# A change to a kernel

A Trainium2 kernel in raw Bass. Each change is traced through the code before it is run; then its result is given, and at the end why.

## The inputs

From the reference program:

~~~python
kernel_name = 'mk_decoder_preln_d4_seqx_r8_b6c9bd'
~~~

The reference program's inputs, by name, type and shape:

~~~text
x: float32 [16, 64, 256]
ctx_512: float32 [16, 64, 64]
L0_attn_Wq: float32 [192, 256]
L0_attn_Wk: float32 [192, 256]
L0_attn_Wv: float32 [384, 256]
L0_attn_Wb: float32 [6, 256]
L0_attn_Wa: float32 [6, 256]
L0_attn_A_log: float32 [6]
L0_attn_dt_bias: float32 [6]
L0_attn_conv_wq: float32 [192, 4]
L0_attn_conv_wk: float32 [192, 4]
L0_attn_conv_wv: float32 [384, 4]
L0_attn_Wg: float32 [384, 256]
L0_attn_norm_w: float32 [64]
L0_attn_Wo: float32 [256, 384]
L0_ffn_gate_w: float32 [256, 8]
L0_ffn_fc1_w: float32 [8, 256, 256]
L0_ffn_fc1_b: float32 [8, 256]
L0_ffn_fc2_w: float32 [8, 256, 256]
L0_ffn_fc2_b: float32 [8, 256]
L0_ffn_alpha: float32 [8]
L1_attn_Wa: float32 [64, 256]
L1_attn_ba: float32 [64]
L1_attn_Wb: float32 [64, 256]
L1_attn_bb: float32 [64]
L1_attn_Wout: float32 [256, 64]
L1_attn_bout: float32 [256]
L1_xattn_Wq: float32 [2048, 256]
L1_xattn_w_kc_q: float32 [16, 128, 192]
L1_xattn_w_kc_kv: float32 [16, 128, 64]
L1_xattn_W_qr: float32 [16, 192, 64]
L1_xattn_W_kr: float32 [16, 64, 64]
L1_xattn_Wo: float32 [256, 2048]
L1_ffn_Wg: float32 [8, 256, 256]
L1_ffn_Wu: float32 [8, 256, 256]
L1_ffn_Wd: float32 [8, 256, 256]
L1_ffn_Ga: float32 [2, 256, 64]
L1_ffn_Gb: float32 [2, 64, 256]
L1_ffn_Ua: float32 [2, 256, 64]
L1_ffn_Ub: float32 [2, 64, 256]
L1_ffn_Da: float32 [2, 256, 64]
L1_ffn_Db: float32 [2, 64, 256]
L1_ffn_Wr: float32 [256, 8]
L1_ffn_temperature: float32 [1]
L2_attn_Wq: float32 [16, 256, 16]
L2_attn_bq: float32 [16, 16]
L2_attn_Wk: float32 [16, 256, 16]
L2_attn_bk: float32 [16, 16]
L2_attn_Wv: float32 [16, 256, 16]
L2_attn_bv: float32 [16, 16]
L2_attn_Wo: float32 [256, 256]
L2_attn_bo: float32 [256]
L2_xattn_Wq: float32 [2048, 256]
L2_xattn_w_kc_q: float32 [16, 128, 192]
L2_xattn_w_kc_kv: float32 [16, 128, 64]
L2_xattn_W_qr: float32 [16, 192, 64]
L2_xattn_W_kr: float32 [16, 64, 64]
L2_xattn_Wo: float32 [256, 2048]
L2_ffn_weight: float32 [256, 256]
L2_ffn_scale: float32 [256]
L2_ffn_expert_masks: float32 [32, 256, 256]
L2_ffn_router_w: float32 [32, 256]
L3_attn_Wq_a: float32 [256, 192]
L3_attn_q_norm_w: float32 [192]
L3_attn_Wq_b: float32 [192, 3072]
L3_attn_Wk_rope: float32 [256, 64]
L3_attn_Wkv_a: float32 [256, 64]
L3_attn_kv_norm_w: float32 [64]
L3_attn_Wkv_b: float32 [64, 4096]
L3_attn_Wo: float32 [2048, 256]
L3_ffn_A: float32 [8, 64, 256]
L3_ffn_Bw: float32 [8, 256, 64]
L3_ffn_Wg: float32 [8, 256]
~~~

## The kernel

This version passes the check below. Parts that the changes do not touch are left out, as marked.

~~~python
from contextlib import ExitStack, contextmanager
import concourse.bass as bass
from concourse import mybir
P = 128
BATCH, SEQ, D = 16, 64, 256
TOK = BATCH * SEQ
NT = TOK // P
KC = D // P
BANK = 512
EPS_LN = 1e-5
ALU = mybir.AluOpType
ACT = mybir.ActivationFunctionType
# ... lines 13 to 20 left out
        self.tensor, self.cols, self.at = tensor, cols, 0
    def take(self, *dims, rows=P, dt=F32):
        n = 1
        for d in dims:
            n *= d
        words = n if dt == F32 or dt == U32 else (n + 1) // 2
        assert self.at + words <= self.cols, (self.at, words, self.cols)
        ap = self.tensor[0:rows, self.at:self.at + words]
        self.at += words
        if dt != F32:
            ap = ap.bitcast(dt)
        if len(dims) > 1:
            names = "abcde"[:len(dims)]
            ap = ap.rearrange("p (" + " ".join(names) + ") -> p " + " ".join(names),
                              **{c: d for c, d in zip(names[1:], dims[1:])})
        return ap
    def clear(self):
        self.at = 0
class Named:
    pass
class Kit:
    @contextmanager
    def stage(self, *names):
        nc = self.nc
        self.serial += 1
        named = {n: nc.alloc_semaphore(f"{n}_{self.serial}") for n in names}
        if self.former:
            nc.clear_and_free_semaphores(self.former)
        self.former = list(named.values())
        with nc.Block() as block:
            yield block, named
class Chain:
    def __init__(self, eng, sem):
        self.eng, self.sem, self.n = eng, sem, 0
    def step(self, ins):
        self.n += 1
        ins.then_inc(self.sem, 1)
        self.eng.wait_ge(self.sem, self.n)
    def add(self, ins):
        self.n += 1
        ins.then_inc(self.sem, 1)
    def settle(self):
        self.eng.wait_ge(self.sem, self.n)
def bc(ap, dim, n):
    lst = [list(p) for p in ap.ap]
    lst.insert(dim, [0, n])
    return bass.AP(tensor=ap.tensor, offset=ap.offset, ap=lst)
# ... lines 68 to 89 left out
def layernorm(k, eps=EPS_LN):
    nc, x, h, hT, ps = k.nc, k.x, k.h, k.hT, k.ps
    stats, mv, std, rstd = k.nstats, k.nmv, k.nstd, k.nrstd
    with k.stage("stats", "aggr", "veps", "std", "rstd", "normed", "turned", "hT") as (block, s):
# ... lines 94 to 109 left out
        def _(pe):
            for j in range(NT):
                pe.wait_ge(s["normed"], j + 1)
                for c in range(KC):
                    at = (j % 4) * P
                    last = nc.tensor.transpose(ps[:, (j // 4) * KC + c, at:at + P], h[:, j, c * P:(c + 1) * P], k.ident)
                last.then_inc(s["turned"], 1)
        @block.scalar
        def _(act):
            act.wait_ge(s["veps"], 1)
            nc.scalar.activation(std, std, ACT.Sqrt).then_inc(s["std"], 1)
            for half in range(2):
                act.wait_ge(s["turned"], 4 * half + 4)
                for c in range(KC):
                    nc.scalar.copy(hT[:, c, half * BANK:(half + 1) * BANK], ps[:, half * KC + c, :]).then_inc(s["hT"], 1)
# ... lines 125 to 156 left out
def norm_copy(k, s, act, i, banks):
    nc = k.nc
    act.wait_ge(s["n_turned"], i + 1)
    nc.scalar.copy(k.hT[:, :, 2 * i * P:(2 * i + 2) * P],
# ... lines 161 to 167 left out
def load_L1_attn(k, w, sem):
    d, eng = k.dram, k.nc.sync
    w.wab = w.region.take(KC, P)
    w.wout = w.region.take(D, rows=64)
    w.bias = w.region.take(2, rows=64)
    w.bout = w.region.take(D)
# ... lines 174 to 178 left out
def row_on_all(ap, n=P):
    return bass.AP(tensor=ap.tensor, offset=ap.offset, ap=[[0, n]] + [list(p) for p in ap.ap])
def stage_L1_attn(k, w):
    nc, ps = k.nc, k.ps
    k.work.clear()
    a = k.work.take(TOK, rows=64)
    b = k.work.take(TOK, rows=64)
    hs = k.work.take(TOK, rows=64)
    S = 64
    with k.stage("proj", "tanh", "cut", "scan", "out", "hb", "xh", "xs", *NORM_SEMS) as (block, s):
        @block.tensor
        def _(pe):
            pe.wait_ge(w.sem, w.loaded)
            for g in range(2):
                for half in range(2):
                    for c in range(KC):
                        last = nc.tensor.matmul(ps[0:S, 2 * g + half, :], w.wab[:, c, g * S:(g + 1) * S],
                                                k.hT[:, c, half * BANK:(half + 1) * BANK], start=c == 0, stop=c == KC - 1)
# ... lines 197 to 206 left out
        def _(act):
            act.wait_ge(w.sem, w.loaded)
# ... lines 209 to 214 left out
        def _(pool):
            pool.wait_ge(w.sem, w.loaded)
            nc.gpsimd.tensor_tensor(k.h, k.h, bc(w.bout, 1, NT), ALU.add).then_inc(s["hb"], 1)
            pool.wait_ge(s["hb"], 1)
            nc.gpsimd.tensor_tensor(k.x, k.x, k.h, ALU.add).then_inc(s["xh"], 1)
        @block.vector
        def _(dve):
            dve.wait_ge(s["tanh"], 1)
            nc.vector.memset(a.rearrange("p (b t) -> p b t", t=SEQ)[:, :, 0:1], 0.0).then_inc(s["cut"], 1)
            dve.wait_ge(s["cut"], 1)
            dve.wait_ge(s["tanh"], 2)
            nc.vector.tensor_tensor_scan(hs, a, b, 0.0, ALU.mult, ALU.add).then_inc(s["scan"], 1)
            dve.wait_ge(s["xh"], 1)
            for i in range(NT // 2):
                dve.wait_ge(s["out"], i + 1)
                nc.vector.tensor_tensor(k.x[:, 2 * i:2 * i + 2, :].rearrange("p a b -> p (a b)"),
                                        k.x[:, 2 * i:2 * i + 2, :].rearrange("p a b -> p (a b)"), ps[:, 4 + i, :],
                                        ALU.add).then_inc(s["xs"], 1)
                dve.wait_ge(s["xs"], i + 1)
                norm_front(k, s, dve, i)
                if i:
                    norm_back(k, s, dve, i - 1)
            norm_back(k, s, dve, NT // 2 - 1)
# ... lines 238 to 260 stand in the diff
    mx = k.work.take(2, 16)
    rs = k.work.take(2, 16)
# ... lines 263 to 273 stand in the diff
            def scores(u):
# ... lines 275 to 290 stand in the diff
                if u >= 1:
                    pe.wait_ge(s["copied"], 2 * u)
                for n in range(8):
                    last = nc.tensor.transpose(ps[:, 4 + n // 4, (n % 4) * P:(n % 4 + 1) * P],
                                               pr[:, u % 2, 2 * n:2 * n + 2, :].rearrange("p a t -> p (a t)"), k.ident)
                last.then_inc(s["turned"], 1)
            def weigh(u):
                j, ip = divmod(u, 2)
                pe.wait_ge(s["copied"], 2 * u + 2)
# ... lines 300 to 318 stand in the diff
                    weigh(u - 2)
            for i in range(NT // 2):
# ... lines 321 to 343 stand in the diff
                if u >= 2:
                    act.wait_ge(s["pv"], u - 1)
                for h in range(2):
                    nc.scalar.copy(pT[:, u % 2, 4 * h:4 * h + 4, :].rearrange("p a b -> p (a b)"), ps[:, 4 + h, :]).then_inc(s["copied"], 1)
                if u in ROOTS_AFTER:
                    for i in ROOTS_AFTER[u]:
                        norm_root(k, s, act, i)
            for i in range(NT // 2):
# ... lines 352 to 362 stand in the diff
                dve.wait_ge(s["scored"], u + 1)
                nc.vector.tensor_reduce(mx[:, u % 2, :], sc, AX.X, ALU.max).then_inc(s["maxed"], 1)
                dve.wait_ge(s["maxed"], u + 1)
                if u >= 2:
                    dve.wait_ge(s["turned"], u - 1)
                nc.vector.tensor_tensor(pr[:, u % 2, :, :], sc, bc(mx[:, u % 2, :], 2, SEQ), ALU.subtract).then_inc(s["centred"], 1)
            def finish(u):
                j, ip = divmod(u, 2)
                dve.wait_ge(s["pv"], u + 1)
                pv = pv_bank(u).rearrange("p (h d) -> p h d", d=9)
                nc.vector.reciprocal(rs[:, u % 2, :], pv[:, :, 8]).then_inc(s["rsum"], 1)
                dve.wait_ge(s["rsum"], u + 1)
                ob = o[:, u % 2, :]
                nc.vector.tensor_tensor(ob.rearrange("p (h d) -> p h d", d=8), pv[:, :, 0:8], bc(rs[:, u % 2, :], 2, 8),
                                        ALU.mult).then_inc(s["normed"], 1)
                dve.wait_ge(s["normed"], u + 1)
                xv = x[:, j, :].rearrange("p (c f) -> p c f", c=2)[:, :, 64 * ip:64 * ip + 64]
                nc.vector.tensor_tensor(xv, xv, ob.rearrange("p (c f) -> p c f", c=2), ALU.add).then_inc(s["added"], 1)
            def front(i):
                dve.wait_ge(s["added"], 4 * i + 4)
                norm_front(k, s, dve, i)
            for u in range(U + 1):
                if u < U:
# ... lines 386 to 390 left out
                if u == U - 1:
                    norm_back(k, s, dve, 0)
                    norm_back(k, s, dve, 1)
            finish(U - 1)
# ... lines 395 to 398 left out
class Latent:
    def __init__(self, room, more, kk, kvt, pm, turned_room):
# ... lines 401 to 403 left out
        self.ctxT = room.take(NH // 2, TOK)
# ... lines 405 to 410 left out
CORE_SEMS = ("narrowed", "q_proj", "q_ready", "scored", "maxed", "centred", "expd", "summed", "recip", "probs", "turned",
             "copied", "pv", "ctx", "out", "added", *NORM_SEMS)
def attend(k, block, s, t, key_rows, q_of, q_hooks, scale, causal=None, turn_banks=(2, 3)):
    nc, ps, x = k.nc, k.ps, k.x
    @block.tensor
    def _(pe):
        def scores(h):
            hh = h % 2
            if h >= 2:
                pe.wait_ge(s["centred"], h - 1)
# ... lines 421 to 423 left out
            r0, r1 = key_rows(h)
            for b in range(BATCH):
                tok, at = b * SEQ, (b // 2) * SEQ
                last = nc.tensor.matmul(ps[64 * (b % 2):64 * (b % 2) + 64, 4 + hh, at:at + SEQ],
                                        q_of(h)[:, tok:tok + SEQ], t.kk[r0:r1, tok:tok + SEQ],
                                        start=causal is None, stop=True, skip_group_check=causal is not None,
                                        tile_position=(r0, 64 * (b % 2)))
            last.then_inc(s["scored"], 1)
        def turn(h):
            pe.wait_ge(s["probs"], h + 1)
            gap = 1 if turn_banks[0] == turn_banks[1] else 2
            if h >= gap:
                pe.wait_ge(s["copied"], h + 1 - gap)
# ... lines 437 to 439 left out
            last.then_inc(s["turned"], 1)
        def weigh(u):
            pe.wait_ge(s["copied"], 2 * u + 2)
            if u:
                pe.wait_ge(s["ctx"], 4 * u)
            for n in range(8):
                jp, b = divmod(n, 2)
# ... lines 447 to 462 left out
        pe.wait_ge(s["centred"], NH)
        for j in range(NT):
            for u in range(NH // 2):
                last = nc.tensor.matmul(ps[:, (0, 1, 4, 5)[j // 2], (j % 2) * D:(j % 2 + 1) * D],
                                        t.ctxT[:, u, j * P:(j + 1) * P], t.pm[:, u, :],
# ... lines 468 to 474 left out
    def _(act):
        def copy_context(u, hh):
            act.wait_ge(s["pv"], u + 1)
            for jj in range(2):
                dst = t.ctxT[64 * hh:64 * hh + 64, u, :].rearrange("p (a j b q) -> p a j b q", j=2, b=2, q=SEQ)[:, :, jj]
                src = ps[64 * jj:64 * jj + 64, 6:8, :].rearrange("p c (a b e q) -> p (c a) b e q", a=2, b=2, e=2)[:, :, :, hh]
                nc.scalar.copy(dst, src).then_inc(s["ctx"], 1)
        for h in range(NH + 7):
# ... lines 483 to 488 left out
            if 4 <= h < NH + 4:
                g = h - 4
                act.wait_ge(s["turned"], g + 1)
                if g >= 4:
                    act.wait_ge(s["pv"], g // 2 - 1)
                nc.scalar.copy(t.pT[:, (g // 2) % 2, g % 2, :, :].rearrange("p a b -> p (a b)"), ps[:, turn_banks[g % 2], :]).then_inc(s["copied"], 1)
            if 2 <= h < NH + 2:
                g = h - 2
                act.wait_ge(s["centred"], g + 1)
                nc.scalar.activation(t.pr[:, g % 3, :, :], t.pr[:, g % 3, :, :], ACT.Exp, scale=scale).then_inc(s["expd"], 1)
        norm_scalar_part(k, s, act, (6, 7))
    @block.vector
    def _(dve):
        def normalise(dve, g):
            pr = t.pr[:, g % 3, :, :]
            sm, rs = t.sm[:, g % 2, :], t.rs[:, g % 2, :]
            dve.wait_ge(s["expd"], g + 1)
# ... lines 506 to 509 left out
            nc.vector.tensor_tensor(pr, pr, bc(rs, 2, SEQ), ALU.mult).then_inc(s["probs"], 1)
        for h in range(NH + 2):
# ... lines 512 to 519 left out
            dve.wait_ge(s["scored"], g + 1)
            nc.vector.tensor_reduce(mx, sc, AX.X, ALU.max).then_inc(s["maxed"], 1)
            dve.wait_ge(s["maxed"], g + 1)
            if g >= 3:
                dve.wait_ge(s["turned"], g - 2)
            nc.vector.tensor_tensor(pr, sc, bc(mx, 2, SEQ), ALU.subtract).then_inc(s["centred"], 1)
# ... lines 526 to 536 left out
    d, eng = k.dram, k.nc.sync
# ... lines 538 to 567 left out
def fold_cross(k, w, t, c1, nf, qf):
    nc, ps = k.nc, k.ps
# ... lines 570 to 573 left out
    with k.stage("vzero", "vals", "c1", "c1s", "c2", "c2s", "nf", "nfs", "pm", "pms", "qf", "qfs", "rope", "dup", "kkT", "kks") as (block, s):
        @block.tensor
        def _(pe):
            pe.wait_ge(w.sem, w.loaded)
# ... lines 578 to 588 left out
            def output_products(g):
                if g:
                    pe.wait_ge(s["pms"], g)
                for i in range(4):
                    h = 4 * g + i
                    last = nc.tensor.matmul(ps[64 * (h % 2):64 * (h % 2) + 64, 2, (i // 2) * D:(i // 2 + 1) * D],
                                            w.kckv[:, h, :], w.wo[:, h, :], start=True, stop=True,
                                            tile_position=(0, 64 * (h % 2)))
# ... lines 597 to 640 left out
        def _(pool):
            nc.gpsimd.memset(t.kvt, 0.0).then_inc(s["vzero"], 1)
# ... lines 643 to 647 left out
        def _(act):
            for g in range(4):
                act.wait_ge(s["c1"], g + 1)
                cv = c1[:, :, 4 * g:4 * g + 4, :].rearrange("p a (i e) d -> p e a i d", e=2)
                for e in range(2):
                    ins = nc.scalar.copy(cv[:, e], ps[0:96, 5 * (g % 2) + e, 0:256].rearrange("p (a i d) -> p a i d", a=2, i=2))
                ins.then_inc(s["c1s"], 1)
                act.wait_ge(s["pm"], g + 1)
                nc.scalar.copy(t.pm[:, 2 * g:2 * g + 2, :].rearrange("p a d -> p (a d)"), ps[:, 2, :]).then_inc(s["pms"], 1)
# ... lines 657 to 661 left out
        def _(dve):
            dve.wait_ge(w.sem, w.loaded)
            cos, sin = bc(w.rope[:, 0, :], 1, 8), w.rope[:, 1, :]
            for e in range(2):
                o, i = slice(32 * e, 32 * e + 32), slice(32 - 32 * e, 64 - 32 * e)
                nc.vector.tensor_tensor(tmp[:, :, o], w.raw[:, :, i], bc(sin[:, o], 1, 8), ALU.mult).then_inc(s["rope"], 1)
# ... lines 668 to 672 left out
            nc.vector.tensor_copy(kvd, bc(w.raw, 2, 2)).then_inc(s["dup"], 1)
            dve.wait_ge(s["vzero"], 1)
            for jj in range(2):
                rows = slice(64 * jj, 64 * jj + 64)
                nc.vector.tensor_copy(t.kvt[rows, :, jj, :], w.raw[rows, :, :]).then_inc(s["vals"], 1)
# ... lines 678 to 689 left out
            for jp in range(4):
                at = (jp % 2) * 256
                nc.vector.tensor_copy(kkv[:, jp], ps[:, 6 + jp // 2, at:at + 256].rearrange("p (b j t) -> p b j t", b=2, j=2)).then_inc(s["kks"], 1)
def stage_L1_xattn(k, w):
    nc, ps = k.nc, k.ps
# ... lines 695 to 704 left out
    k.work.at = mark
# ... lines 706 to 708 left out
    with k.stage(*CORE_SEMS) as (block, s):
# ... lines 710 to 717 left out
        def act_q(act, h):
            u, half = divmod(h, 2)
            act.wait_ge(s["q_proj"], h + 1)
            if u >= 2:
                act.wait_ge(s["scored"], 2 * u - 2)
            nc.scalar.copy(qb[:, u % 2, half * BANK:(half + 1) * BANK], ps[:, half, :]).then_inc(s["q_ready"], 1)
# ... lines 724 to 728 left out
def stage_L2_xattn(k, w):
    nc, ps = k.nc, k.ps
# ... lines 731 to 739 left out
    w.region.at = 2 * 2 * SEQ
# ... lines 741 to 747 left out
    with k.stage("cosed", "sined", "roped", *CORE_SEMS) as (block, s):
# ... lines 749 to 771 left out
        def dve_q(dve, h):
            for v in (2 * h, 2 * h + 1):
# ... lines 774 to 777 left out
                nc.vector.tensor_tensor(rv, ps[0:96, 0:2, :].rearrange("p a (b t) -> p a b t", t=SEQ),
                                        bc(w.table[:, 0, :, :], 2, 8), ALU.mult).then_inc(s["cosed"], 1)
                if v:
                    dve.wait_ge(s["roped"], v)
                nc.vector.tensor_tensor(sn.rearrange("p a (b t) -> p a b t", t=SEQ), swapped,
                                        bc(w.table[:, 1, :, :], 2, 8), ALU.mult).then_inc(s["sined"], 1)
        def copy_q(act, v):
            h, half = divmod(v, 2)
            act.wait_ge(s["narrowed"], v + 1)
            if h >= 4:
                act.wait_ge(s["scored"], h - 3)
            r = slice(64 * (h % 2), 64 * (h % 2) + 64)
            nc.scalar.copy(qb[r, (h // 2) % 2, half * BANK:(half + 1) * BANK], ps[r, 2, :]).then_inc(s["q_ready"], 1)
# ... lines 791 to 806 left out
    d, eng, r = k.dram, k.nc.sync, w.region
# ... lines 808 to 833 left out
def stage_L3_attn(k, w):
    nc, ps = k.nc, k.ps
# ... lines 836 to 849 left out
    with k.stage("lat", "sq", "mean", "std", "rstd", "qn", "km", "kvn", "kra", "krb") as (block, s):
        @block.tensor
        def _(pe):
            pe.wait_ge(w.sem, w.loaded)
# ... lines 854 to 870 left out
        def _(dve):
            dve.wait_ge(s["lat"], NT)
            dve.wait_ge(s["sq"], 2 * NT)
            dve.wait_ge(w.sem, w.loaded)
            krv = kr[:, 0:8, :]
            nc.vector.tensor_tensor(km[:, :, 64:128], ps[:, :, 256:320], bc(w.rope[:, 0, :], 1, NT), ALU.mult).then_inc(s["kra"], 1)
            nc.vector.tensor_tensor(krv, ps[:, :, 320:384], bc(w.rope[:, 1, :], 1, NT), ALU.mult).then_inc(s["kra"], 1)
# ... lines 878 to 889 left out
    with k.stage("vzero", "t_qn", "t_km", "c_qn", "c_km", "c_lat", "t_kv", "nope", "noped", "pm", "pms", "kvs") as (block, s):
# ... lines 891 to 922 left out
        def _(pool):
            nc.gpsimd.memset(kvt, 0.0).then_inc(s["vzero"], 1)
        @block.scalar
        def _(act):
            for g in range(4):
                act.wait_ge(s["pm"], g + 1)
                nc.scalar.copy(pm[:, 2 * g:2 * g + 2, :].rearrange("p a d -> p (a d)"), ps[:, 7, :]).then_inc(s["pms"], 1)
        @block.vector
        def _(dve):
            for g in range(2):
                dve.wait_ge(s["t_qn"], g + 1)
                for a in range(2):
                    ins = nc.vector.tensor_scalar(qnT[:, a, g * BANK:(g + 1) * BANK], ps[0:96, 2 * g + a, :], w.qw[:, a:a + 1], None,
                                                  ALU.mult)
                ins.then_inc(s["c_qn"], 1)
                dve.wait_ge(s["t_km"], g + 1)
                nc.vector.tensor_copy(kk[:, g * BANK:(g + 1) * BANK], ps[:, 4 + g, :]).then_inc(s["c_km"], 1)
                for jp in range(2):
                    ins = nc.vector.tensor_copy(
                        lat[:, (2 * g + jp) * 256:(2 * g + jp + 1) * 256].rearrange("p (b j t) -> p b j t", b=2, j=2),
                        ps[0:64, 4 + g, jp * 256:(jp + 1) * 256].rearrange("p (j b t) -> p b j t", j=2, b=2))
                ins.then_inc(s["c_lat"], 1)
# ... lines 945 to 949 left out
            dve.wait_ge(s["vzero"], 1)
# ... lines 951 to 953 left out
    w.region.at = w.mark
    t = Latent(w.region, k.work, kk, kvt, pm, Region(k.h.rearrange("p j d -> p (j d)"), NT * D))
    hi = slice(64, 128)
    with k.stage("q_top", "cosed", "sined", *CORE_SEMS) as (block, s):
        def pe_q(pe, h):
            for v in (2 * h, 2 * h + 1):
# ... lines 960 to 963 left out
                tok = slice(half * BANK, (half + 1) * BANK)
                for a in range(2):
                    nc.tensor.matmul(ps[:, 0, :], w.nr[:, a, h, :], qnT[:, a, tok], start=a == 0, stop=a == 1)
                for a in range(2):
                    last = nc.tensor.matmul(ps[hi, 1, :], w.sw[:, a, h, :], qnT[:, a, tok], start=a == 0, stop=a == 1,
                                            tile_position=(0, 64))
                last.then_inc(s["q_proj"], 1)
        def act_q(act, h):
            for v in (2 * h, 2 * h + 1):
                act.wait_ge(s["q_proj"], v + 1)
                if h >= 3:
                    act.wait_ge(s["scored"], h - 2)
                nc.scalar.copy(qb[0:64, h % 3, (v % 2) * BANK:(v % 2 + 1) * BANK], ps[0:64, 0, :]).then_inc(s["q_top"], 1)
        def dve_q(dve, h):
            for v in (2 * h, 2 * h + 1):
                dve.wait_ge(s["q_proj"], v + 1)
                if h >= 3:
                    dve.wait_ge(s["scored"], h - 2)
# ... lines 982 to 1009 left out
def softmax_rows(k, dve, chain, s, logits, pr, mx, sm):
# ... lines 1011 to 1013 left out
    nc.vector.tensor_tensor(pr, logits, bc(mx, 2, E), ALU.subtract).then_inc(s["shifted"], 1)
# ... lines 1015 to 1025 left out
    d, eng, r = k.dram, k.nc.sync, w.region
# ... lines 1027 to 1038 left out
    nc, ps, x, E = k.nc, k.ps, k.x, 8
# ... lines 1040 to 1142 left out
    d, eng, r = k.dram, k.nc.sync, w.region
# ... lines 1144 to 1158 left out
    nc, ps, x, E = k.nc, k.ps, k.x, 8
# ... lines 1160 to 1283 left out
    d, eng, r = k.dram, k.nc.sync, w.region
    w.mask = r.take(32, KC, D)
    w.wT, w.router, w.scale = k.fixed.take(KC, D), k.fixed.take(KC, 32), k.fixed.take(D)
# ... lines 1287 to 1289 left out
    eng.dma_start(w.scale, row_on_all(d[p + "scale"])).then_inc(sem, 16)
# ... lines 1291 to 1294 left out
    nc, ps, x, E = k.nc, k.ps, k.x, 32
# ... lines 1296 to 1369 left out
    d, eng, r = k.dram, k.nc.sync, w.region
# ... lines 1371 to 1376 left out
def stage_L3_ffn(k, w):
    nc, ps, x, E, R = k.nc, k.ps, k.x, 8, 64
# ... lines 1379 to 1385 left out
    with k.stage("logits", "shifted", "exps", "chain", "low", "kept", "turned", "copied", "y", "added") as (block, s):
# ... lines 1387 to 1414 left out
        def _(act):
            act.wait_ge(s["shifted"], 1)
            nc.scalar.activation(pr, pr, ACT.Exp).then_inc(s["exps"], 1)
            for j in range(NT):
                act.wait_ge(s["turned"], j + 1)
                if j >= 2:
                    act.wait_ge(s["y"], j - 1)
                nc.scalar.copy(lowT[:, j % 2, :], ps[:, 2 + j % 2, :]).then_inc(s["copied"], 1)
        @block.vector
        def _(dve):
# ... lines 1425 to 1430 left out
            for j in range(NT + 2):
                if j < NT:
                    dve.wait_ge(s["low"], j + 1)
                    if j >= 2:
                        dve.wait_ge(s["turned"], j - 1)
                    nc.vector.tensor_tensor(low[:, j % 2, :].rearrange("p (e r) -> p e r", r=R),
                                            ps[:, j % 2, :].rearrange("p (e r) -> p e r", r=R), bc(sel[:, j, :], 2, R), ALU.mult).then_inc(s["kept"], 1)
# ... lines 1438 to 1441 left out
    d, eng, r = k.dram, k.nc.sync, w.region
# ... lines 1443 to 1452 left out
def stage_L2_attn(k, w):
    nc, ps, x = k.nc, k.ps, k.x
    k.work.clear()
    r = w.region
    qT, kexp = r.take(KC, TOK), r.take(KC, 2, TOK)
# ... lines 1458 to 1462 left out
    with k.stage("bk", "qk", "copied", "xb") as (block, s):
        @block.tensor
        def _(pe):
            pe.wait_ge(w.sem, w.loaded)
# ... lines 1467 to 1474 left out
        def _(pool):
            pool.wait_ge(w.sem, w.loaded)
            nc.gpsimd.tensor_tensor(x, x, bc(w.bo, 1, NT), ALU.add).then_inc(s["xb"], 1)
        @block.vector
        def _(dve):
            dve.wait_ge(w.sem, w.loaded)
            for g in range(2):
                nc.vector.tensor_scalar(bk[:, g, :], w.bias[:, 1, :], w.pmask[:, g:g + 1], None, ALU.mult).then_inc(s["bk"], 1)
            for m in range(2):
                dve.wait_ge(s["qk"], m + 1)
                nc.vector.tensor_scalar(qT[:, m, :], ps[:, 2 * m:2 * m + 2, :].rearrange("p a b -> p (a b)"), w.bias[:, 0, m:m + 1], None,
                                        ALU.add).then_inc(s["copied"], 1)
        @block.scalar
        def _(act):
            act.wait_ge(w.sem, w.loaded)
            act.wait_ge(s["bk"], 2)
            for m in range(2):
                act.wait_ge(s["qk"], m + 3)
                for g in range(2):
                    nc.scalar.activation(kexp[:, m, g, :], ps[:, 4 + 2 * m:6 + 2 * m, :].rearrange("p a b -> p (a b)"), ACT.Identity,
                                         bias=bk[:, g, m:m + 1], scale=w.pmask[:, g:g + 1]).then_inc(s["copied"], 1)
    with k.stage("v", "vzero", "vals", "scored", "maxed", "centred", "expd", "summed", "recip", "probs", "turned", "copied", "pv",
                 "yT", "out", "added", *NORM_SEMS) as (block, s):
        @block.tensor
        def _(pe):
# ... lines 1500 to 1507 left out
            def scores(u):
                c, i = divmod(u, 4)
                if u == 0:
                    pe.wait_ge(s["vals"], 4)
                else:
                    pe.wait_ge(s["centred"], u)
# ... lines 1514 to 1521 left out
                last.then_inc(s["scored"], 1)
            def turn(u):
                pe.wait_ge(s["probs"], u + 1)
                if u:
                    pe.wait_ge(s["copied"], 2 * u)
# ... lines 1527 to 1529 left out
                last.then_inc(s["turned"], 1)
            def weigh(u):
                c, i = divmod(u, 4)
                pe.wait_ge(s["copied"], 2 * u + 2)
                for b in range(BATCH):
                    last = nc.tensor.matmul(ps[32 * i:32 * i + 32, 4 + 2 * c + b // 8, (b % 8) * SEQ:(b % 8 + 1) * SEQ],
                                            vblk[:, b, u, :, :].rearrange("p g d -> p (g d)"),
                                            pT[:, u % 2, b // 2, 64 * (b % 2):64 * (b % 2) + 64], start=True, stop=True,
                                            tile_position=(0, 32 * i))
# ... lines 1539 to 1547 left out
            pe.wait_ge(s["centred"], 8)
            pe.wait_ge(s["copied"], 16)
# ... lines 1550 to 1558 left out
        def _(pool):
            nc.gpsimd.memset(vblk, 0.0).then_inc(s["vzero"], 1)
        def copy_turned(act, u):
            act.wait_ge(s["turned"], u + 1)
            if u >= 2:
                act.wait_ge(s["pv"], u - 1)
            for n in range(2):
                nc.scalar.copy(pT[:, u % 2, 4 * n:4 * n + 4, :].rearrange("p a b -> p (a b)"), ps[:, 2 + n, :]).then_inc(s["copied"], 1)
# ... lines 1567 to 1571 left out
        def _(act):
            for u in range(8):
                act.wait_ge(s["centred"], u + 1)
                nc.scalar.activation(pr[:, u % 2, :, :], pr[:, u % 2, :, :], ACT.Exp, scale=0.25).then_inc(s["expd"], 1)
# ... lines 1576 to 1583 left out
        def _(dve):
            dve.wait_ge(s["vzero"], 1)
            for n in range(4):
                dve.wait_ge(s["v"], n + 1)
                for g in range(2):
                    rows = slice(64 * g, 64 * g + 64)
                    ins = nc.vector.tensor_copy(vblk[rows, 4 * n:4 * n + 4, :, g, :],
                                                ps[rows, n, :].rearrange("p (b h d) -> p b h d", b=4, d=16))
                ins.then_inc(s["vals"], 1)
            def centre(u):
                sc = ps[:, 0:2, :].rearrange("p a (h t) -> p (a h) t", t=SEQ)
                dve.wait_ge(s["scored"], u + 1)
                nc.vector.tensor_reduce(mx[:, u % 2, :], sc, AX.X, ALU.max).then_inc(s["maxed"], 1)
                dve.wait_ge(s["maxed"], u + 1)
                if u >= 2:
                    dve.wait_ge(s["turned"], u - 1)
                nc.vector.tensor_tensor(pr[:, u % 2, :, :], sc, bc(mx[:, u % 2, :], 2, SEQ), ALU.subtract).then_inc(s["centred"], 1)
            def normalise(u):
                p, a, b = pr[:, u % 2, :, :], sm[:, u % 2, :], rs[:, u % 2, :]
                dve.wait_ge(s["expd"], u + 1)
# ... lines 1604 to 1607 left out
                nc.vector.tensor_tensor(p, p, bc(b, 2, SEQ), ALU.mult).then_inc(s["probs"], 1)
# ... lines 1609 to 1623 left out
    d, eng, r = k.dram, k.nc.sync, w.region
# ... lines 1625 to 1648 left out
def stage_L0_attn(k, w):
    nc, ps, x = k.nc, k.ps, k.x
# ... lines 1651 to 1663 left out
    with k.stage("proj", "conv", "silu", "gate", "gated", "ba", "bac") as (block, s):
        @block.tensor
        def _(pe):
            pe.wait_ge(w.sem, w.loaded)
# ... lines 1668 to 1690 left out
        def _(dve):
            for n in range(7):
                m = widths[n]
                dve.wait_ge(s["proj"], n + 1)
                src = ps[0:m, 2 * (n % 3):2 * (n % 3) + 2, :].rearrange("p a (b t) -> p (a b) t", t=SEQ)
                y = dst(n)[0:m, :].rearrange("p (b t) -> p b t", t=SEQ)
                taps = w.conv[0:m, n, :]
                nc.vector.tensor_scalar(y, src, taps[:, 3:4], None, ALU.mult).then_inc(s["conv"], 1)
# ... lines 1699 to 1703 left out
        def _(act):
# ... lines 1705 to 1713 left out
            nc.scalar.copy(decay, ba[:, :, 6:12]).then_inc(s["bac"], 1)
# ... lines 1715 to 1717 left out
    with k.stage("z", "az", "e", "ln", "ea", "g", "sq", "ss", "lns", "rinv", "unit", "vT", "vc", "wn") as (block, s):
# ... lines 1719 to 1735 left out
        def _(pool):
            nc.gpsimd.tensor_tensor(gate.rearrange("p j (h d) -> p (j h) d", d=DV0), gate.rearrange("p j (h d) -> p (j h) d", d=DV0),
                                    bc(w.norm, 1, NT * NH0), ALU.mult).then_inc(s["wn"], 1)
        @block.scalar
        def _(act):
            act.wait_ge(s["az"], 1)
            nc.scalar.activation(e, az, ACT.Exp, scale=-1.0).then_inc(s["e"], 1)
# ... lines 1743 to 1746 left out
            for n in range(4):
# ... lines 1748 to 1753 left out
                nc.scalar.activation(rinv[:, n % 2, :], rinv[:, n % 2, :], ACT.Exp, scale=-0.5).then_inc(s["rinv"], 1)
        @block.vector
        def _(dve):
            nc.vector.tensor_tensor(sq[:, 0, :], qk[:, 0, :], qk[:, 0, :], ALU.mult).then_inc(s["sq"], 1)
            nc.vector.tensor_tensor(sq[:, 1, :], qk[:, 1, :], qk[:, 1, :], ALU.mult).then_inc(s["sq"], 1)
            nc.vector.tensor_tensor(z, decay, bc(w.rows[:, 1, :], 1, NT), ALU.add).then_inc(s["z"], 1)
# ... lines 1760 to 1767 left out
            nc.vector.scalar_tensor_tensor(decay, z, -1.0, bc(w.rows[:, 0, :], 1, NT), ALU.mult, ALU.mult).then_inc(s["g"], 1)
# ... lines 1769 to 1781 left out
    k.work.at, r.at = mark
# ... lines 1783 to 1798 left out
    with k.stage(*names) as (block, s):
# ... lines 1800 to 1804 left out
        def _(pe):
            def products(g):
# ... lines 1807 to 1815 left out
                for q, bank in ((2, 1), (0, 2)):
                    for i in range(4):
                        j = unit(g, i)[1]
                        last = nc.tensor.matmul(ps[:, 3 * a + bank, i * P:(i + 1) * P], qk[rows, 2 + n, j * P:(j + 1) * P],
                                                qk[rows, q + n, j * P:(j + 1) * P], start=True, stop=True,
                                                tile_position=(32 * (h % 3), 0))
                last.then_inc(s["KQ"], 1)
            def turn(g):
# ... lines 1824 to 1828 left out
                last.then_inc(s["turned"], 1)
# ... lines 1830 to 1851 left out
            def solve(g):
# ... lines 1853 to 1858 left out
                last.then_inc(s["U"], 1)
# ... lines 1860 to 1880 left out
        def _(pool):
            for pair in range(6):
# ... lines 1883 to 1890 left out
                for l in range(6):
                    for g in (2 * pair, 2 * pair + 1):
                        a = g % 2
                        pool.wait_ge(s["F"], g + 1)
                        if g >= 2:
                            pool.wait_ge(s["U"], g - 1)
                            pool.wait_ge(s["W"], nth(g - 2, 5, 5))
                        nc.gpsimd.tensor_tensor(Fl[a][l], F[a], bc(w.level[:, l, :], 1, 4), ALU.mult).then_inc(s["Fl"], 1)
        @block.scalar
        def _(act):
            for pair in range(6):
                for g in (2 * pair, 2 * pair + 1):
# ... lines 1903 to 1906 left out
                    nc.scalar.activation(flat(dec[a]), ps[:, 3 * a, :], ACT.Exp).then_inc(s["expd"], 1)
                for l in range(1, 6):
                    for g in (2 * pair, 2 * pair + 1):
# ... lines 1910 to 1913 left out
                        nc.scalar.copy(flat(Wm[a]), ps[:, 3 * a, :]).then_inc(s["Ws"], 1)
                for g in (2 * pair, 2 * pair + 1):
                    a = g % 2
                    act.wait_ge(s["U"], g + 1)
                    if g >= 2:
                        act.wait_ge(s["O"], g - 1)
                    nc.scalar.copy(flat(Um[a]), ps[:, 3 * a, 0:4 * DV0]).then_inc(s["Us"], 1)
# ... lines 1921 to 1927 left out
        def _(dve):
            for pair in range(6):
                for g in (2 * pair, 2 * pair + 1):
                    a = g % 2
                    dve.wait_ge(s["expd"], g + 1)
# ... lines 1933 to 1948 left out
                for g in (2 * pair, 2 * pair + 1):
                    a = g % 2
                    dve.wait_ge(s["turned"], g + 1)
# ... lines 1952 to 1959 left out
    r.at = mark[1]
    k.work.at = mark[0] + NT * 384
# ... lines 1962 to 1964 left out
    with k.stage("sq", "ss", "eps", "std", "rstd", "on", "og", "turned", "copied", "y", "added",
                 *NORM_SEMS) as (block, s):
        @block.scalar
        def _(act):
# ... lines 1969 to 1971 left out
            for j in range(NT):
                act.wait_ge(s["turned"], j + 1)
                nc.scalar.copy(oT[:, j, :, :].rearrange("p a b -> p (a b)"), ps[:, j % 4, 0:384]).then_inc(s["copied"], 1)
# ... lines 1975 to 1987 left out
        def _(dve):
# ... lines 1989 to 1995 left out
            for j in range(NT):
                nc.vector.tensor_tensor(heads(o_tm)[:, j], heads(o_tm)[:, j], bc(ss[:, j, :], 2, DV0), ALU.mult).then_inc(s["on"], 1)
# ... lines 1998 to 2007 left out
        def _(pe):
            for j in range(NT + 1):
                if j < NT:
                    pe.wait_ge(s["og"], j + 1)
                    if j >= 4:
                        pe.wait_ge(s["copied"], j - 3)
                    for c in range(3):
                        last = nc.tensor.transpose(ps[:, j % 4, c * P:(c + 1) * P], o_tm[:, j, c * P:(c + 1) * P], k.ident)
                    last.then_inc(s["turned"], 1)
                if j >= 1:
                    i = j - 1
                    pe.wait_ge(s["copied"], i + 1)
# ... lines 2020 to 2035 left out
def decoder(nc, dram, out):
    with ExitStack() as ctx:
# ... lines 2038 to 2044 left out
        k.ps = ctx.enter_context(nc.psum_tensor("ps", [P, 8, BANK], F32))
# ... lines 2046 to 2050 left out
        k.hT = fixed.take(KC, TOK)
# ... lines 2052 to 2060 left out
        def start_loads(n):
            if n < len(STAGES):
                w = Named()
                w.region = Region(wreg[n % 2], W_COLS)
                w.sem = nc.alloc_semaphore(f"weights_of_{STAGES[n]}")
                w.loaded = SUBLAYERS[STAGES[n]][0](k, w, w.sem)
                loads[n] = w
        start_loads(0)
        for n, layer in enumerate(STAGES):
            start_loads(n + 1)
            if n == 0:
                layernorm(k)
            SUBLAYERS[layer][1](k, loads[n])
        with nc.Block() as block:
            @block.sync
            def _(sp):
                sp.dma_start(out.rearrange("b t d -> (b t) d").rearrange("(j p) d -> p j d", p=P), k.x).then_inc(stored, 16)
                sp.wait_ge(stored, 16)
def lay_out(inputs):
    import numpy as np
    i = {n: np.asarray(a) for n, a in inputs.items()}
# ... lines 2082 to 2088 stand in the diff
        widen = (lambda a: np.repeat(a, 2, 1)) if repeat else (lambda a: np.concatenate([a, a], 1))
        c, s = widen(np.cos(f)), widen(np.sin(f))
        return c, np.concatenate([-s[:, :dim // 2], s[:, dim // 2:]], 1)
    c, s = rope(64, True)
    o["const_rope64"] = np.tile(np.stack([c, s], 1), (2, 1, 1))
    c, s = rope(64, False)
    o["const_rope64b"] = np.tile(np.stack([c, s], 1), (2, 1, 1))
    o["const_rope64T"] = np.tile(np.stack([c.T, s.T], 1), (2, 1, 1))
    c, s = rope(192, True)
    o["const_rope192"] = np.stack([c.T.reshape(2, 96, SEQ), s.T.reshape(2, 96, SEQ)], 1).transpose(2, 1, 0, 3)
    o["const_causal"] = np.tile(np.where(np.arange(SEQ)[None, :] > np.arange(SEQ)[:, None], -1e30, 0), (2, NT)).astype(np.float32)
    o["const_rev"] = np.tile(np.arange(32, 0, -1, dtype=np.float32), (P, 1))
    p = "L0_ffn_"
    for n in ("gate_w", "fc1_w", "fc2_w", "fc2_b", "alpha"):
        o[p + n] = i[p + n]
    o[p + "fc1_b"] = i[p + "fc1_b"].reshape(8, 2, P).transpose(2, 1, 0)
    p = "L1_ffn_"
    for n in ("Wg", "Wu", "Wd", "Gb", "Ub", "Db", "Wr", "temperature"):
        o[p + n] = i[p + n]
# ... lines 2108 to 2111 left out
    o[p + "scale"] = i[p + "scale"]
# ... lines 2113 to 2121 left out
    o[p + "bias"] = np.stack([i[p + b].reshape(2, P).T for b in ("bq", "bk", "bv")], 1)
    o["const_pmask"] = ((np.arange(P)[:, None] // 16) % 2 == np.arange(2)).astype(np.float32)
    p = "L0_attn_"
    o[p + "WqkvT"] = np.concatenate([T(i[p + n]) for n in ("Wq", "Wk", "Wv")], 1)
    o[p + "WgT"], o[p + "WoT"] = T(i[p + "Wg"]), T(i[p + "Wo"])
    o[p + "WbaT"] = np.concatenate([T(i[p + "Wb"]), T(i[p + "Wa"])], 1)
    o[p + "conv_qk"] = np.concatenate([i[p + "conv_wq"], i[p + "conv_wk"]]).reshape(4, 96, 4).transpose(1, 0, 2)
# ... lines 2129 to 2131 left out
    a, b = np.arange(P)[:, None], np.arange(P)[None, :]
    same = a // SEQ == b // SEQ
    o["const_tri"] = np.stack([(a > b) & same, (a <= b) & same], 1).astype(np.float32)
    o["const_level"] = np.stack([(a // (2 << l) == b // (2 << l)) & (b // (1 << l) % 2 == 1) & (a // (1 << l) % 2 == 0)
                                 for l in range(LEVELS)], 1).astype(np.float32)
    o["const_head"] = (np.arange(96)[:, None] // DH0 == np.arange(96)[None, :] // DH0).astype(np.float32)
# ... lines 2138 to 2148 left out
    swap = lambda a: np.concatenate([a[..., 32:], a[..., :32]], -1)
# ... lines 2150 to 2153 left out
    o[p + "Wall"] = np.concatenate([i[p + "Wq_a"], i[p + "Wkv_a"], i[p + "Wk_rope"], swap(i[p + "Wk_rope"])], 1)
    o[p + "q_norm_w"], o[p + "kv_norm_w"] = i[p + "q_norm_w"].reshape(2, 96).T, i[p + "kv_norm_w"]
    o["L1_attn_WabT"] = np.concatenate([T(i["L1_attn_Wa"]), T(i["L1_attn_Wb"])], 1)
    o["L1_attn_WoutT"] = T(i["L1_attn_Wout"])
    o["L1_attn_bab"] = np.stack([i["L1_attn_ba"], i["L1_attn_bb"]], 1)
    o["L1_attn_bout"] = i["L1_attn_bout"]
    return {n: np.ascontiguousarray(a) for n, a in o.items()}
def kernel(**inputs):
# ... lines 2162 to 2167 left out
    out = nc.dram_tensor("out_0_dram", (BATCH, SEQ, D), F32, kind="ExternalOutput").ap()
# ... lines 2169 to 2171 left out
~~~

## The check

Each version is built for the chip and then run in the instruction-level simulator with its race detector on. The run must end, and the outputs must be finite and agree with the reference within bounds. A version can fail by a data race, a semaphore race, a deadlock, NaN or inf, wrong values, a read of memory that it has not written, or a refusal by the build. The simulator fills memory that was never written with NaN and refuses most reads of bytes that still belong to an earlier tile. The race detector takes semaphore waits and drains, with what follows from them, as order. Queue order serves between TensorE's matmuls and transposes, except in the row-tile case below; on another engine it does not order a compute instruction's write after an earlier compute instruction's read, whatever the distance. It also counts as data races, when nothing orders them, two engines on one PSUM bank and 32-partition quadrant, reads included; two matmuls from different row tiles of one tiling mode into one bank and quadrant; and two Pool instructions in which different Q7 cores both read or both write the same 16 partitions, the cores being counted from each operand's start partition. A wait on an engine's compute instruction covers its earlier compute instructions. Most reads of SBUF or PSUM bytes last written under another tensor's name are refused, padding included.

## Change 1, to the kernel above

~~~diff
--- before.py
+++ after.py
@@ -238,23 +238,29 @@
 GQA_KV, GQA_G, GQA_D = 8, 4, 8
 def load_gqa(k, w, sem):
     d, eng = k.dram, k.nc.sync
-    w.krep = w.region.take(2, TOK)
+    w.krep = w.region.take(2, 2, NT, SEQ)
     w.vt = w.region.take(BATCH, GQA_KV * GQA_D)
-    w.gmask = w.region.take(GQA_G)
+    w.gmask = w.region.take(2 * GQA_G)
     for c in range(2):
-        for kv in range(4):
-            r0 = (4 * c + kv) * GQA_D
-            src = d["ctxT"][r0:r0 + GQA_D, :]
-            eng.dma_start(w.krep[32 * kv:32 * kv + 32, c, :],
-                          bass.AP(tensor=src.tensor, offset=src.offset, ap=[[0, GQA_G], [TOK, GQA_D], [1, TOK]])).then_inc(sem, 16)
+        for ip in range(2):
+            for b in range(2):
+                for ii in range(2):
+                    r0 = (4 * c + 2 * ip + ii) * GQA_D
+                    src = d["ctxT"][r0:r0 + GQA_D, b * SEQ:]
+                    row = 64 * b + 32 * ii
+                    for g in range(GQA_G):
+                        at = row + g * GQA_D
+                        eng.dma_start(w.krep[at:at + GQA_D, c, ip, :, :],
+                                      bass.AP(tensor=src.tensor, offset=src.offset, ap=[[TOK, GQA_D], [P, NT], [1, SEQ]])).then_inc(sem, 16)
     for half in range(2):
         eng.dma_start(w.vt[64 * half:64 * half + 64, :, :], d["ctx_512"].rearrange("b t d -> t b d")).then_inc(sem, 16)
     eng.dma_start(w.gmask, d["const_gmask"]).then_inc(sem, 16)
-    return 16 * 11
+    return 16 * (64 + 3)
 def stage_gqa(k, w):
     nc, ps, x = k.nc, k.ps, k.x
     k.work.clear()
-    kexp = w.region.take(2, BATCH, GQA_G, SEQ)
+    hd = w.region.take(3, 2, P)
+    kd = w.region.take(3, 2, 2 * GQA_G, SEQ)
     vblk = w.region.take(BATCH, GQA_KV, 2, 9)
     pr = k.work.take(2, 16, SEQ)
     pT = k.work.take(2, 8, P)
@@ -263,11 +269,10 @@
     o = k.work.take(2, P)
     U = 2 * NT
     scale = float(GQA_D) ** -0.5
-    hv = k.hT
     ROOTS_AFTER = {U - 3: (0, 1), U - 1: (2, 3)}
     def pv_bank(u):
         return ps[:, 6 + u % 2, 0:144]
-    with k.stage("spread", "vzero", "vones", "vals", "scored", "maxed", "centred", "expd", "turned", "copied",
+    with k.stage("hzero", "hd", "spread", "vzero", "vones", "vals", "scored", "maxed", "centred", "expd", "turned", "copied",
                  "pv", "rsum", "normed", "added", *NORM_SEMS) as (block, s):
         @block.tensor
         def _(pe):
@@ -275,16 +280,11 @@
                 j, ip = divmod(u, 2)
                 if u >= 2:
                     pe.wait_ge(s["centred"], u - 1)
+                pe.wait_ge(s["hd"], u + 1)
+                pe.wait_ge(s["spread"], u + 1)
                 for c in range(2):
-                    for b in range(2):
-                        for ii in range(2):
-                            i = 2 * ip + ii
-                            tok = j * P + b * SEQ
-                            last = nc.tensor.matmul(
-                                ps[64 * b:64 * b + 64, 2 * ip + ii, c * 256:c * 256 + 256],
-                                hv[32 * i:32 * i + 32, c, tok:tok + SEQ],
-                                kexp[32 * i:32 * i + 32, c, 2 * j + b, :, :].rearrange("p g t -> p (g t)"),
-                                start=True, stop=True, tile_position=(32 * i, 64 * b))
+                    last = nc.tensor.matmul(ps[:, 2 * ip + c, :], hd[:, u % 3, c, :],
+                                            kd[:, u % 3, c, :, :].rearrange("p g t -> p (g t)"), start=True, stop=True)
                 last.then_inc(s["scored"], 1)
             def turn(u):
                 pe.wait_ge(s["expd"], u + 1)
@@ -300,19 +300,19 @@
                 if u >= 2:
                     pe.wait_ge(s["normed"], u - 1)
                 for n in range(8):
-                    ii, c, gp = n // 4, (n // 2) % 2, n % 2
+                    c, ii = n // 4, (n // 2) % 2
                     for b in range(2):
-                        at = 72 * c + 36 * ii + 18 * gp
+                        at = 18 * n
                         last = nc.tensor.matmul(pv_bank(u)[64 * b:64 * b + 64, at:at + 18],
                                                 pT[:, u % 2, n, 64 * b:64 * b + 64],
                                                 vblk[:, 2 * j + b, 4 * c + 2 * ip + ii, :, :].rearrange("p g d -> p (g d)"),
                                                 start=True, stop=True, tile_position=(0, 64 * b))
                 last.then_inc(s["pv"], 1)
-            pe.wait_ge(s["spread"], 8)
-            pe.wait_ge(s["vals"], 2)
             for u in range(U + 2):
                 if u < U:
                     scores(u)
+                if u == 2:
+                    pe.wait_ge(s["vals"], 2)
                 if 1 <= u <= U:
                     turn(u - 1)
                 if u >= 2:
@@ -321,23 +321,42 @@
                 norm_turn(k, s, pe, i, (0, 1))
         @block.gpsimd
         def _(pool):
+            def spread(u):
+                j, ip = divmod(u, 2)
+                if u >= 3:
+                    pool.wait_ge(s["scored"], u - 2)
+                nc.gpsimd.tensor_tensor(kd[:, u % 3, :, :, :], bc(w.krep[:, :, ip, j, :], 2, 2 * GQA_G),
+                                        bc(bc(w.gmask, 1, 2), 3, SEQ), ALU.mult).then_inc(s["spread"], 1)
+            nc.gpsimd.memset(hd, 0.0).then_inc(s["hzero"], 1)
+            pool.wait_ge(w.sem, w.loaded)
+            spread(0)
             nc.gpsimd.memset(vblk, 0.0).then_inc(s["vzero"], 1)
+            spread(1)
             pool.wait_ge(s["vzero"], 1)
             for g in range(2):
                 nc.gpsimd.memset(vblk[64 * g:64 * g + 64, :, :, g, 8:9], 1.0).then_inc(s["vones"], 1)
-            pool.wait_ge(w.sem, w.loaded)
             for g in range(2):
                 r = slice(64 * g, 64 * g + 64)
                 nc.gpsimd.tensor_copy(vblk[r, :, :, g, 0:8], w.vt[r, :, :].rearrange("p b (h d) -> p b h d", d=8)).then_inc(s["vals"], 1)
             pool.wait_ge(s["vones"], 2)
+            for u in range(2, U):
+                spread(u)
         @block.scalar
         def _(act):
-            act.wait_ge(w.sem, w.loaded)
-            for g in range(2):
-                for c in range(2):
-                    nc.scalar.activation(kexp[:, c, :, g, :], w.krep[:, c, :].rearrange("p (b t) -> p b t", t=SEQ), ACT.Copy,
-                                         scale=w.gmask[:, g:g + 1]).then_inc(s["spread"], 1)
+            def queries(u):
+                j, ip = divmod(u, 2)
+                if u >= 3:
+                    act.wait_ge(s["scored"], u - 2)
+                for b in range(2):
+                    ins = nc.scalar.copy(hd[64 * b:64 * b + 64, u % 3, :, b * SEQ:(b + 1) * SEQ],
+                                         k.hT[64 * ip:64 * ip + 64, :, j * P + b * SEQ:j * P + (b + 1) * SEQ])
+                ins.then_inc(s["hd"], 1)
+            act.wait_ge(s["hzero"], 1)
+            queries(0)
+            queries(1)
             for u in range(U):
+                if u + 2 < U:
+                    queries(u + 2)
                 act.wait_ge(s["centred"], u + 1)
                 nc.scalar.activation(pr[:, u % 2, :, :], pr[:, u % 2, :, :], ACT.Exp, scale=scale).then_inc(s["expd"], 1)
                 act.wait_ge(s["turned"], u + 1)
@@ -352,11 +371,6 @@
                 norm_copy(k, s, act, i, (0, 1))
         @block.vector
         def _(dve):
-            dve.wait_ge(w.sem, w.loaded)
-            for g in range(2, 4):
-                for c in range(2):
-                    nc.vector.tensor_scalar(kexp[:, c, :, g, :], w.krep[:, c, :].rearrange("p (b t) -> p b t", t=SEQ),
-                                            w.gmask[:, g:g + 1], None, ALU.mult).then_inc(s["spread"], 1)
             def centre(u):
                 ip = u % 2
                 sc = ps[:, 2 * ip:2 * ip + 2, :].rearrange("p a (h t) -> p (a h) t", t=SEQ)
@@ -2082,7 +2096,7 @@
     T = lambda a: np.ascontiguousarray(np.swapaxes(a, -1, -2))
     o = {"x": i["x"], "ctx_512": i["ctx_512"]}
     o["ctxT"] = i["ctx_512"].reshape(TOK, 64).T
-    o["const_gmask"] = ((np.arange(P)[:, None] // GQA_D) % GQA_G == np.arange(GQA_G)).astype(np.float32)
+    o["const_gmask"] = ((np.arange(P)[:, None] // GQA_D) % (2 * GQA_G) == np.arange(2 * GQA_G)).astype(np.float32)
     def rope(dim, repeat):
         inv = (1.0 / 10000.0 ** (np.arange(0, dim, 2, dtype=np.float32) / np.float32(dim))).astype(np.float32)
         f = np.arange(SEQ, dtype=np.float32)[:, None] * inv[None, :]
~~~

### Trace

1. Hunks in order.
- `load_gqa`: `w.krep` becomes (2,2,NT,SEQ), `w.gmask` 8 columns, 64 key DMAs of 8 partitions, count `16 * (64 + 3)`.
- `kexp` replaced by `hd` (3,2,128) and `kd` (3,2,8,64) in `w.region`.
- `hv` removed; semaphores "hzero" and "hd" added.
- `scores`: waits on "hd" and "spread"; one full-array matmul per c into bank `2 * ip + c`.
- `weigh`: new `c, ii`, `at = 18 * n`; the "vals" wait moves to u == 2; the "spread" >= 8 wait goes.
- Pool: memset of `hd`, `spread(u)` writes `kd`.
- ScalarE: `kexp` block removed, `queries(u)` writes `hd`.
- VectorE: `kexp` block and its `w.sem` wait removed.
- `lay_out`: `const_gmask` becomes [128, 8].

2. Loads. DMAs: 2·2·2·2·4 = 64, plus two for `w.vt` and one for `w.gmask`, so 67 × 16 = 1072. Destination rows `64b + 32ii + 8g` tile partitions 0 to 127 for each (c, ip). Source `[[TOK, 8], [P, NT], [1, SEQ]]` from column b·64: for b = 1, j = 7 the last column is 64 + 896 + 63 = 1023. For c = 1, ip = 1, ii = 1, r0 = 56, rows 56 to 63 of 64. In bounds, shapes 8 × 8 × 64 on both sides. `pool.wait_ge(w.sem, w.loaded)` waits for the full count.

3. Space, in words. Before: krep 2048, vt 1024, gmask 4, kexp 8192, vblk 2304. After: 2048, 1024, 8, hd 768, kd 3072, vblk 2304. The total falls from 13572 to 9224.

4. Score values. `hd[64b + r, slot, c, 64b + t] = hT[64ip + r, c, 128j + 64b + t]`; the off-diagonal blocks keep the memset's zeros. Old queries for kv index i = 2ip + ii sat at partitions 32i + 8g + d, which is 64ip + r with r = 32ii + 8g + d. Key partition p = 64b + 32ii + 8g + d holds kv head 4c + 2ip + ii, batch 2j + b. The mask selects (p // 8) % 8 = 4ii + g. Output row 64b + t sums only over partitions of batch b; column block G = 4ii + g gives query head g against kv head 4c + 2ip + ii. The output is 512 fp32 columns, one bank. The products equal the old ones.

5. Head order downstream. `sc` over banks 2ip, 2ip + 1 gives h = 8c + 4ii + g. `turn` block n holds h = 2n, 2n + 1, so c = n // 4, ii = (n // 2) % 2, gp = n % 2, as written. The old offset 72c + 36ii + 18gp equals 18(4c + 2ii + gp) = 18n; for n = 5: c = 1, ii = 0, gp = 1, 72 + 18 = 90 = 18·5. `finish` therefore finds the layout it expects.

6. `hd` ordering. ScalarE writes follow `act.wait_ge(s["hzero"], 1)`. TensorE reads slot u % 3 after "hd" >= u + 1; the increment rides on the second copy and covers the first. Overwrite: `queries(3)` writes slot 0 after "scored" >= 1; `queries(15)` writes slot 0 after "scored" >= 13, which is `scores(12)`. The b = 0, ip = 1 copy moves partitions 64–127 to 0–63; `copy_context` uses start partitions 0 and 64 crosswise on ScalarE as well, and the Trainium skill does not forbid it for this engine. `k.hT` is written before this stage; ScalarE's later `norm_copy` write waits on "n_turned", whose `norm_turn` comes after `scores(15)`, itself behind "hd" >= 16.

7. `kd` ordering against TensorE. `spread(u)` for u >= 3 waits "scored" >= u − 2, the reader of the same slot. Only Pool increments "spread", once per u. Operands are SBUF, four dimensions, 128 partitions from 0.

8. Removed waits. VectorE lost `w.sem`; `centre` and `finish` read no loaded tensor. ScalarE lost it too and reads no loaded tensor. `weigh(0)` runs at u = 2 behind "vals" >= 2, and the check states that this wait covers Pool's earlier memsets.

9. Deadlock? Pool needs `scores(u − 3)`. ScalarE in trip u: `queries(u + 2)` needs `scores(u − 1)`. TensorE `scores(u)` needs `queries(u)`, issued in ScalarE trip u − 2, which needs only earlier work (`scores(u − 3)`, `centre(u − 3)`, `turn(u − 3)`, "pv" from earlier `weigh`). `scores(0)`, `scores(1)` need only the prologues. No cycle. PSUM: `scores(u)` waits "centred" >= u − 1 for its banks; banks 0–3 now have a single row tile.

10. Pool against Pool. The Trainium skill, page "GPSIMD Engine Reference", warns that consecutive Pool instructions are no barrier between cores. The check counts cores from each operand's start partition. Pool sequence:
- memset `hd`; wait `w.sem`; `spread(0)`; memset `vblk`; `spread(1)`; wait "vzero" >= 1.
- memset ones at partitions 0–63, then at 64–127.
- copies at 0–63, then 64–127; wait "vones" >= 2.
- `spread(2)` to `spread(15)`.

The first group all starts at partition 0, so core k serves partitions 16k to 16k + 15 throughout. Instructions at 64–127 use cores 0–3 by the check's count, where a full-width instruction uses cores 4–7.

11. Is `spread(1)` finished before the write at 64–127? `spread(1)` is issued after the `vblk` memset. `pool.wait_ge(s["vzero"], 1)` covers that memset and earlier instructions, hence `spread(0)`, but not `spread(1)`. No Pool wait on "spread" stands anywhere. So `spread(1)` writes partitions 64–127 of `kd` with cores 4–7 while `memset(vblk[64:128, ..., 1, 8:9], 1.0)` writes partitions 64–127 with cores 0–3, unordered. The rule as worded names the same 16 partitions, not the same bytes: both write them, by different cores.

12. After the copies. `pool.wait_ge(s["vones"], 2)` covers the memsets but not the two `tensor_copy` instructions, which increment "vals". `spread(2)` has no wait of its own. The g = 1 copy reads and writes partitions 64–127 with cores 0–3; `spread(2)` reads and writes them with cores 4–7. This is a second unordered pair. The first order comes at `spread(5)`: "scored" >= 3 precedes the "vals" wait on TensorE, though `scores(2)` follows "spread" >= 3; either way `spread(2)` is uncovered. In the old sequence every unordered Pool pair had equal start partitions or disjoint partitions, so both pairs are new.

13. Weighing. Values, space, counts, slot reuse and progress close in steps 2 to 9. Steps 11 and 12 leave two Pool pairs with no wait between them on any schedule; the tensors differ, but the check's rule is stated per partition group. The pair `spread(1)` and the ones memset at 64–127 is met first. The forecast is a data race on the Pool engine; the version would pass only if the detector also required overlapping bytes.

Verdict before the run: it fails with a data race (chance of passing: 22 in 100).

### Result

The version failed with a data race.

~~~text
RaceCondition: Serialization hazard (Pool instruction with Q7 core 4 writing SBUF partitions 64-79 then Pool instruction with Q7 core 0 writing SBUF partitions 64-79): the earlier instruction is Pool instruction #133 and engine Pool is only synchronized with Pool instructions through #132 when the current instruction issues; two Q7 cores both reading, or both writing, the same 16 SBUF partitions at the same time can corrupt data and hang the Pool engine (seen on trn2 hardware). Make the Pool engine wait for the earlier instruction's completion before it issues the current one.
Earlier instruction:
I-3677 :  PL TensorTensor out=[dt.float32@weights1_set+4872:[[16384, 128], [1, 1024]]] in=[dt.float32@weights1_set+512:[[16384, 128], [1024, 2], [0, 8], [1, 64]], dt.float32@weights1_set+3072:[[16384, 128], [0, 2], [1, 8], [0, 64]]] op=AluOpType.mult  update:S[spread_7]++1
Current instruction:
I-3680 :  PL Memset out=[dt.float32@weights1_set+1055513:[[16384, 64], [18, 128]]] mode=Const constant=1065353216  update:S[vones_7]++1
~~~

## Trying a fix

Step 11 found it: Pool #133 is `spread(1)`, writing `kd` slot 1 at +4872, while the vzero wait orders only through #132; I-3680 is the g = 1 ones memset. Step 12's pair, g = 1 copy against `spread(2)`, is the same slip and also gets a wait.

~~~diff
--- before.py
+++ after.py
@@ -334,4 +334,5 @@
             spread(1)
             pool.wait_ge(s["vzero"], 1)
+            pool.wait_ge(s["spread"], 2)
             for g in range(2):
                 nc.gpsimd.memset(vblk[64 * g:64 * g + 64, :, :, g, 8:9], 1.0).then_inc(s["vones"], 1)
@@ -340,4 +341,5 @@
                 nc.gpsimd.tensor_copy(vblk[r, :, :, g, 0:8], w.vt[r, :, :].rearrange("p b (h d) -> p b h d", d=8)).then_inc(s["vals"], 1)
             pool.wait_ge(s["vones"], 2)
+            pool.wait_ge(s["vals"], 2)
             for u in range(2, U):
                 spread(u)
~~~

The "spread" >= 2 wait completes `spread(1)` before any instruction starts at partition 64; the "vals" >= 2 wait completes both copies before `spread(2)`. Both waits count only Pool increments already issued, and `spread(0)` and `spread(1)` wait for no scores, so no deadlock arises. Space and semaphore totals stay as they were. What remains is a fault that the first one hid, perhaps in a left-out line or the new ScalarE copies across partitions; a pass is likely. Chance of passing: 86 in 100.

The patched version passed the check.

The patch cures the fault: both waits order real work, and the change stays whole. The run shows that with both waits in place no further fault is left that the simulator finds; the patched version was not run on a chip. The "vals" wait was not tested alone, so the run does not prove it needed. Given up is the overlap of `spread(1)` with the ones memsets and of the copies with `spread(2)`.

## Why change 1 failed

Two Q7 cores may not both write, or both read, the same 16 partitions unordered, even in different tensors, and the cores are counted from each operand's start partition. This rule comes from the check and the message. In the passing kernel the "vzero" wait sufficed, because the `vblk` memset was the last full-width Pool instruction of the stage before the half-width ones, and none followed them.

The message reports corruption and Pool hangs on trn2. The Trainium skill, page "GPSIMD Engine Reference", confirms that consecutive Pool instructions are no barrier.

The trace in hindsight. Step 11 decided it and holds. The count of two pairs in step 13 is short: the g = 1 copy is also unordered against `spread(1)`, and against `spread(3)` and `spread(4)`, since the first order comes at `spread(5)`; the same two added waits cover these. The result settles the doubt in step 13: the detector needs no overlapping bytes, since `kd` and `vblk` are disjoint. The failing run stopped before the pair in step 12, which rests on the code; the patched version adds a wait there. That version keeps the count 1072 and the crosswise ScalarE copy, so the simulator accepts both. Steps 6 and 8 rested in part on left-out lines: `norm_turn` and the norm helpers.

To carry over. When a change adds a Pool instruction, look for others whose operands start at another partition, so that different cores both read, or both write, the same 16 partitions. Check that a wait or an explicit drain on the Pool engine covers the earlier one of each such pair before the later one issues, directly or through another engine's semaphore, even where the tensors differ.
